# A change to a kernel

A Trainium2 kernel in Tile for eight cores. Each change is traced through the code before it is run; then its result is given, and at the end why.

## The inputs

From the reference program:

~~~python
kernel_name = 'mk_sandwich_d1_jaxref_r2_9a5a61'
~~~

The reference program's inputs, by name, type and shape, before any split over the cores:

~~~text
L0_attn_x: bfloat16 [2, 4096, 512]
L0_attn_w_qkv: bfloat16 [1536, 512]
L0_attn_w_proj: bfloat16 [512, 512]
L0_attn_b_proj: bfloat16 [512]
L0_ffn_Wq: bfloat16 [512, 512]
L0_ffn_Wk: bfloat16 [512, 512]
L0_ffn_Wv: bfloat16 [512, 512]
L0_ffn_Wqa: bfloat16 [512, 64]
L0_ffn_Wqb: bfloat16 [64, 512]
L0_ffn_Wka: bfloat16 [512, 64]
L0_ffn_Wkb: bfloat16 [64, 512]
L0_ffn_Wg1a: bfloat16 [512, 16]
L0_ffn_Wg1b: bfloat16 [16, 512]
L0_ffn_bg1: bfloat16 [512]
L0_ffn_Wg2a: bfloat16 [512, 16]
L0_ffn_Wg2b: bfloat16 [16, 512]
L0_ffn_bg2: bfloat16 [512]
L0_ffn_We: bfloat16 [512, 4]
L0_ffn_Wga: bfloat16 [512, 64]
L0_ffn_Wgb: bfloat16 [64, 512]
L0_ffn_norm_w: bfloat16 [64]
L0_ffn_Wo: bfloat16 [512, 512]
~~~

## The kernel

This version passes the check below.

~~~python
from concourse import mybir, bass
import concourse.tile as tile
from concourse.libnrt import get_dma_mask_from_physical, logical_to_physical_core_id
F = mybir.ActivationFunctionType
A = mybir.AluOpType
X = mybir.AxisListType
f32 = mybir.dt.float32
bf = mybir.dt.bfloat16
NCH = 8
P = 128
D = 512
GROUPS = [list(range(8))]
LN_EPS = 1e-5
ATT_EPS = 1.1920928955078125e-07
P_ATT = "L0_attn_"
P_FFN = "L0_ffn_"
def input_shard_spec():
    return {"L0_attn_x": ("core_a", ("core_b", "hbm"), None)}
def kernel(tc, ins, outs):
    nc = tc.nc
    v, s, g, pe, sy = nc.vector, nc.scalar, nc.gpsimd, nc.tensor, nc.sync
    out = outs[0]
    pid = nc.vector.partition_id()
    def order(prev, cur):
        if prev is not None:
            tc.add_manual_dep(
                cur.ins,
                prev.ins.name,
                mybir.DependencyInfo(mybir.DependencyClass.NoSync, mybir.DependencyReason.DATA),
                reason="psum group order",
            )
        return cur
    with tc.sbuf_pool(name="const", bufs=1) as cp, \
            tc.sbuf_pool(name="work", bufs=4) as wp, \
            tc.psum_pool(name="pmm", bufs=6) as pm, \
            tc.psum_pool(name="pacc", bufs=1) as pa:
        def mm(shape=(P, 512), dt=f32):
            return pm.tile(list(shape), dt, tag="mm", name="mm")
        def pipe(fn, n, lag=1, live=()):
            live, i, step = list(live), len(live), 0
            while live or i < n:
                if i < n and step % lag == 0:
                    live.append(fn(i))
                    i += 1
                step += 1
                keep = []
                for t in live:
                    try:
                        next(t)
                        keep.append(t)
                    except StopIteration:
                        pass
                live = keep
        def send_to(cc, sem, src_ap, dst_of, targets, acquire):
            for arm in tc.SwitchCoreId([mybir.EngineType.Pool], n=128):
                rank = arm.logical % 8
                def phys(r):
                    return logical_to_physical_core_id(arm.logical - rank + r) % 128
                for t in targets(rank):
                    cc.remote_dma(dst_of(rank), src_ap, remote_sem=sem, pid=phys(t) % 8, routing_id=arm.pa.rid,
                                  dma_engine_mask=get_dma_mask_from_physical(phys(rank), phys(t)))
                if not targets(rank):
                    cc.wait_entry_barrier(synchronizes=[])
                total = sum(bin(get_dma_mask_from_physical(phys(r), phys(rank))).count("1") for r in range(8) if rank in targets(r))
                if total:
                    cc.wait_inc(sem, total, acquire=acquire)
        early = tc.sbuf_pool(name="early", bufs=1)
        er = early.__enter__()
        xs = cp.tile([P, NCH, D], bf, name="xs")
        xv = ins["L0_attn_x"][0].rearrange("(c p) d -> p c d", p=P)
        wraw = er.tile([P, 16, D], bf, name="wraw")
        wqkv = ins["L0_attn_w_qkv"].rearrange("(o p) d -> p o d", p=P)
        def xload(i):
            sy.dma_start(out=xs[:, 2 * i:2 * i + 2, :], in_=xv[:, 2 * i:2 * i + 2, :])
        xload(0)
        sy.dma_start(out=wraw[:, 4:8, :], in_=wqkv[:, 4:8, :])
        sy.dma_start(out=wraw[:, 8:12, :], in_=wqkv[:, 8:12, :])
        for i in range(1, 4):
            xload(i)
        sy.dma_start(out=wraw[:, 0:4, :], in_=wqkv[:, 0:4, :])
        sy.dma_start(out=wraw[:, 12:16, :], in_=ins["L0_attn_w_proj"].rearrange("(o p) d -> p o d", p=P))
        def wload(name):
            t = cp.tile([P, 4, D], bf, name="w_" + name)
            sy.dma_start(out=t[:], in_=ins[P_FFN + name].rearrange("(k p) d -> p k d", p=P))
            return t
        wsm = cp.tile([P, 4, 260], bf, name="wsm")
        v.memset(wsm[:], 0.0)
        with nc.allow_non_contiguous_dma(reason="small weights"):
            for nm, c0, w in (("Wqa", 0, 64), ("Wka", 64, 64), ("Wga", 128, 64), ("Wg1a", 192, 16), ("Wg2a", 224, 16), ("We", 256, 4)):
                sy.dma_start(out=wsm[:, :, c0:c0 + w], in_=ins[P_FFN + nm].rearrange("(k p) d -> p k d", p=P))
        xT = cp.tile([P, 4, NCH * P], bf, name="xT")
        for c in range(2, NCH):
            sy.dma_start_transpose(out=xT[:, :, c * P:(c + 1) * P], in_=xs[:, c, :])
        wb = cp.tile([P, 5, D], bf, name="wb")
        v.memset(wb[:], 0.0)
        wbq, wbk, wbg, wbz1, wbz2 = [wb[:, i, :] for i in range(5)]
        sy.dma_start(out=wb[0:64, 0, :], in_=ins[P_FFN + "Wqb"][:])
        sy.dma_start(out=wb[64:128, 1, :], in_=ins[P_FFN + "Wkb"][:])
        sy.dma_start(out=wb[0:64, 2, :], in_=ins[P_FFN + "Wgb"][:])
        sy.dma_start(out=wb[64:80, 3, :], in_=ins[P_FFN + "Wg1b"][:])
        sy.dma_start(out=wb[80:81, 3, :], in_=ins[P_FFN + "bg1"][:].unsqueeze(0))
        sy.dma_start(out=wb[96:112, 4, :], in_=ins[P_FFN + "Wg2b"][:])
        sy.dma_start(out=wb[112:113, 4, :], in_=ins[P_FFN + "bg2"][:].unsqueeze(0))
        bpc = cp.tile([P, 4], bf, name="bpc")
        with nc.allow_non_contiguous_dma(reason="bias column"):
            sy.dma_start(out=bpc[:], in_=ins["L0_attn_b_proj"].rearrange("(k p) -> p k", p=P))
        bpr = cp.tile([1, D], bf, name="bpr")
        sy.dma_start(out=bpr[:], in_=ins["L0_attn_b_proj"][:].unsqueeze(0))
        nw = cp.tile([P, 1], bf, name="nw")
        sy.dma_start(out=nw[0:64, :], in_=ins[P_FFN + "norm_w"][:].unsqueeze(1))
        sy.dma_start(out=nw[64:128, :], in_=ins[P_FFN + "norm_w"][:].unsqueeze(1))
        wkv = cp.tile([P, 2, 4, D], bf, name="wkv")
        wq = wload("Wq")
        wo = wload("Wo")
        for i, nm in enumerate(("Wk", "Wv")):
            sy.dma_start(out=wkv[:, i], in_=ins[P_FFN + nm].rearrange("(k p) d -> p k d", p=P))
        ident = cp.tile([P, P], bf, name="ident")
        lmask = cp.tile([P, P], bf, name="lmask")
        tm = cp.tile([P, P], bf, name="tm")
        g.memset(ident[:], 1.0)
        g.affine_select(ident[:], ident[:], pattern=[[-1, P]], compare_op=A.is_equal, fill=0.0, base=0, channel_multiplier=1)
        g.memset(lmask[:], 1.0)
        g.affine_select(lmask[:], lmask[:], pattern=[[1, P]], compare_op=A.is_ge, fill=0.0, base=0, channel_multiplier=-1)
        g.memset(tm[:, 0:64], 1.0 / 16)
        g.affine_select(tm[:, 0:64], tm[:, 0:64], pattern=[[-1, 64]], compare_op=A.is_ge, fill=0.0, base=-1, channel_multiplier=1)
        g.memset(tm[64:128, 0:64], 0.0)
        g.memset(tm[:, 64:128], -1.0 / 16)
        g.affine_select(tm[:, 64:128], tm[:, 64:128], pattern=[[1, 64]], compare_op=A.is_ge, fill=0.0, base=64, channel_multiplier=-1)
        g.memset(tm[0:64, 64:128], 0.0)
        indh = cp.tile([P, 2], bf, name="indh")
        g.memset(indh[:], 0.0)
        g.memset(indh[0:64, 0:1], -1.0 / 16)
        g.memset(indh[64:128, 1:2], -1.0 / 16)
        bmask = cp.tile([P, 4], bf, name="bmask")
        g.memset(bmask[:], 0.0)
        for q in range(4):
            g.memset(bmask[32 * q:32 * q + 32, q:q + 1], 1.0)
        ones1 = cp.tile([1, P], bf, name="ones1")
        g.memset(ones1[:], 1.0)
        onesb = cp.tile([P, P], bf, name="onesb")
        v.memset(onesb[:], 1.0)
        selrow = cp.tile([P, P], bf, name="selrow")
        v.memset(selrow[:], 0.0)
        v.memset(selrow[0:1, 80:81], 1.0)
        v.memset(selrow[0:1, 112:113], 1.0)
        eps = cp.tile([P, 1], f32, name="eps")
        v.memset(eps[:], LN_EPS)
        hpow = cp.tile([P, 16], f32, name="hpow")
        v.memset(hpow[:, 0:8], -0.5)
        v.memset(hpow[:, 8:16], 0.5)
        def rsqrt(dst, var, n, scale=1.0, inv=None, pool=True):
            t = wp.tile([P, 8], f32, tag="rs_t", name="rs_t", bufs=8)
            if pool:
                v.tensor_scalar(t[:, 0:n], var, LN_EPS, None, op0=A.add)
                g.tensor_tensor(dst, t[:, 0:n], hpow[:, 0:n], op=A.pow)
                if inv is not None:
                    g.tensor_tensor(inv, t[:, 0:n], hpow[:, 8:8 + n], op=A.pow)
                return
            act(t[:, 0:n], var, F.Ln, bias=eps[:], scale=float(scale))
            act(dst, t[:, 0:n], F.Exp, scale=-0.5)
        def ln_stats(src, rs, pool=True):
            st = wp.tile([P, 6], f32, tag="ln_st", name="ln_st", bufs=8)
            mv = wp.tile([P, 2], f32, tag="ln_mv", name="ln_mv", bufs=8)
            v.bn_stats(st[:], src)
            v.bn_aggr(mv[:], st[:])
            rsqrt(rs, mv[:, 1:2], 1, pool=pool)
            return mv
        jk = er.tile([P, 4, D], bf, name="jk")
        wmean = er.tile([P, 12], f32, name="wmean")
        first = {}
        def centre(blk):
            for o in range(4):
                r = blk * 4 + o
                if blk == 0:
                    order(first["kk"], v.tensor_scalar(jk[:, o, :], wraw[:, r, :], 1.0 / D, 0.0, op0=A.mult, op1=A.add, accum_out=wmean[:, r:r + 1]))
                elif o < 3:
                    v.tensor_scalar(jk[:, o, :], wraw[:, r, :], 1.0 / D, 0.0, op0=A.mult, op1=A.add, accum_out=wmean[:, r:r + 1])
                else:
                    s.activation(jk[:, o, :], wraw[:, r, :], F.Copy, scale=1.0 / D, accum_out=wmean[:, r:r + 1])
            for o in range(4):
                r = blk * 4 + o
                v.tensor_scalar(wraw[:, r, :], wraw[:, r, :], wmean[:, r:r + 1], None, op0=A.subtract)
        wT = er.tile([P, 4, 2048], bf, name="wT")
        cnt = [0]
        def evac(o_, i_):
            cnt[0] += 1
            if cnt[0] % 2:
                s.copy(o_, i_)
            else:
                first["ev"] = v.tensor_copy(o_, i_)
        def wtrans(blk):
            for i in range(4):
                pt = mm((P, 512), bf)
                for o in range(4):
                    pe.transpose(pt[:, o * P:(o + 1) * P], wraw[:, blk * 4 + o, i * P:(i + 1) * P], ident[:])
                evac(wT[:, i, blk * 512:(blk + 1) * 512], pt[:])
        def transpose4(dst, src):
            pt = mm((P, 4, P), bf)
            for i in range(4):
                pe.transpose(pt[:, i, :], src[:, i * P:(i + 1) * P], ident[:])
            s.copy(dst, pt[:])
        cx0 = pa.tile([P, 2, 256], f32, tag="acc0", name="cx0")
        cx1 = pa.tile([P, 2, 256], f32, tag="acc1", name="cx1")
        cx = [cx0, cx1]
        vx_t = []
        for i in range(4):
            vx = er.tile([P, 4, 129], bf, name=f"vx{i}")
            g.memset(vx[:, :, 128:129], 1.0)
            vx_t.append(vx)
        sdA = cp.tile([P, NCH], f32, name="sdA")
        def x_stats(c):
            st = wp.tile([P, 6], f32, tag="ln_st", name="ln_st", bufs=8)
            mv = wp.tile([P, 2], f32, tag="ln_mv", name="ln_mv", bufs=8)
            rs = wp.tile([P, 1], f32, tag="ln_rs", name="ln_rs", bufs=8)
            order(first.get("ev"), v.bn_stats(st[:], xs[:, c, :]))
            v.bn_aggr(mv[:], st[:])
            rsqrt(rs[:], mv[:, 1:2], 1, inv=sdA[:, c:c + 1])
            return rs
        rs_first = []
        for c in range(2):
            transpose4(xT[:, :, c * P:(c + 1) * P], xs[:, c, :])
            rs_first.append(x_stats(c))
        for blk in (1, 2):
            centre(blk)
            wtrans(blk)
        prev = [None, None]
        lgA = cp.tile([P, NCH, 4], f32, name="lgA")
        def l1a(c):
            ts = slice(c * P, (c + 1) * P)
            if c > 1:
                rs = x_stats(c)
            else:
                rs = rs_first[c]
            if c == 3:
                centre(0)
                for o in range(4):
                    sy.dma_start_transpose(out=wT[:, :, o * P:(o + 1) * P], in_=wraw[:, o, :])
            yield
            yield
            kp = mm()
            for i in range(4):
                pe.matmul(kp[:], lhsT=xT[:, i, ts], rhs=wT[:, i, 512:1024], start=i == 0, stop=i == 3)
            kk = er.tile([P, D], bf, tag="kk", name="kk", bufs=4)
            kki = v.tensor_scalar(kk[:], kp[:], 0.0, rs[:], op0=A.max, op1=A.mult)
            first.setdefault("kk", kki)
            vp = mm()
            for i in range(4):
                pe.matmul(vp[:], lhsT=xT[:, i, ts], rhs=wT[:, i, 1024:1536], start=i == 0, stop=i == 3)
            vx = vx_t[c % 4]
            s.activation(vx[:, :, 0:128], vp[:].rearrange("p (a b) -> p a b", a=4), F.Copy, scale=rs[:])
            ep = mm((P, 4))
            for i in range(4):
                pe.matmul(ep[:], lhsT=xT[:, i, ts], rhs=wsm[:, i, 256:260], start=i == 0, stop=i == 3)
            v.tensor_copy(lgA[:, c, :], ep[:])
            yield
            for gi in range(4):
                m = pe.matmul(cx[gi // 2][:, gi % 2, 0:129], lhsT=kk[:, gi * P:(gi + 1) * P], rhs=vx[:, gi, :],
                              start=(c == 0 and gi % 2 == 0), stop=(c == NCH - 1), skip_group_check=True)
                prev[gi // 2] = order(prev[gi // 2], m)
            yield
        pipe(l1a, NCH, 1)
        w2p = mm((P, 7, 4))
        for cb in range(4):
            for ob_ in range(4):
                pe.matmul(w2p[:, cb, :], lhsT=wraw[:, 12 + ob_, cb * P:(cb + 1) * P], rhs=wsm[:, ob_, 256:260], start=ob_ == 0, stop=ob_ == 3)
        for i in range(4):
            pe.matmul(w2p[:, 4, :], lhsT=onesb[:], rhs=wsm[:, i, 256:260], start=i == 0, stop=i == 3)
        for i in range(4):
            pe.matmul(w2p[0:1, 5, :], lhsT=bpc[:, i:i + 1], rhs=wsm[:, i, 256:260], start=i == 0, stop=i == 3)
        w2f = cp.tile([P, 4, 4], f32, name="w2f")
        w2 = cp.tile([P, 4, 8], bf, name="w2")
        v.tensor_copy(w2f[:], w2p[:, 0:4, :])
        w2c = cp.tile([P, 4, 4], f32, name="w2c")
        swe = cp.tile([P, 4], f32, name="swe")
        v.tensor_copy(swe[:], w2p[:, 4, :])
        bwf = cp.tile([1, 4], f32, name="bwf")
        bw = cp.tile([1, 8], bf, name="bw")
        v.tensor_copy(bwf[:], w2p[0:1, 5, :])
        bwc = cp.tile([1, 4], f32, name="bwc")
        csend = cp.tile([P, 4, 33], bf, name="csend")
        for b in range(2):
            for q in range(4):
                v.tensor_copy(csend[32 * q:32 * q + 32, 2 * b:2 * b + 2, 0:32], cx[b][32 * q:32 * q + 32, :, 32 * q:32 * q + 32])
            v.tensor_copy(csend[:, 2 * b:2 * b + 2, 32:33], cx[b][:, :, 128:129])
        call = er.tile([P, 8, 132], bf, name="call")
        with tc.collective(replica_groups=GROUPS, shared_outs=[call[:]], sems=1) as cc:
            (recv,) = cc.sems
            inc = cc.remote_dma_broadcast_einops(call[:], csend[:].rearrange("p a b -> p (a b)"), remote_sem=recv, repeat="R p f -> S p R f")
            cc.wait_inc(recv, inc, acquire=[call[:]])
        nc.scalar.preload_act_table_set("softplus_and_others")
        qT = er.tile([P, 4, NCH * P], bf, name="qT")
        def qproj(h, gi):
            ts = slice(h * 512, (h + 1) * 512)
            qp = mm()
            for i in range(4):
                pe.matmul(qp[:], lhsT=wT[:, i, gi * P:(gi + 1) * P], rhs=xT[:, i, ts], start=i == 0, stop=i == 3)
            s.activation(qT[:, gi, ts], qp[:], F.Relu)
        wpm = er.tile([P, 4], f32, name="wpm")
        for i in range(4):
            pt = mm((P, 512), bf)
            for o in range(4):
                pe.transpose(pt[:, o * P:(o + 1) * P], wraw[:, 12 + o, i * P:(i + 1) * P], ident[:])
            s.activation(wT[:, i, 1536:2048], pt[:], F.Copy, accum_out=wpm[:, i:i + 1])
        s.activation(wpm[:], wpm[:], F.Copy, scale=-1.0 / D)
        for i in range(4):
            s.activation(wT[:, i, 1536:2048], wT[:, i, 1536:2048], F.Identity, bias=wpm[:, i:i + 1])
        bpm = er.tile([1, 1], f32, name="bpm")
        v.tensor_reduce(out=bpm[:], in_=bpr[:], op=A.add, axis=X.X)
        v.tensor_scalar(bpm[:], bpm[:], -1.0 / D, None, op0=A.mult)
        v.tensor_scalar(bpr[:], bpr[:], bpm[:], None, op0=A.add)
        for gi in range(4):
            qproj(0, gi)
        v.tensor_scalar(wq[:], wq[:], 0.125, None, op0=A.mult)
        v.tensor_scalar(wbq, wbq, 0.125, None, op0=A.mult)
        v.tensor_scalar(sdA[:], sdA[:], ATT_EPS, None, op0=A.mult)
        nwf = cp.tile([P, 1], f32, name="nwf")
        v.tensor_copy(nwf[:], nw[:])
        womean = er.tile([P, 4], f32, name="womean")
        for i in range(4):
            v.tensor_scalar(jk[:, i, :], wo[:, i, :], 1.0 / D, 0.0, op0=A.mult, op1=A.add, accum_out=womean[:, i:i + 1])
        for i in range(4):
            v.tensor_scalar(wo[:, i, :], wo[:, i, :], womean[:, i:i + 1], nwf[:], op0=A.subtract, op1=A.mult)
        with tc.high_priority():
            csum = cp.tile([P, 132], f32, name="csum")
            half = (pid // 4) * (4 * 132)
            v.tensor_reduce(out=csum[:], in_=call[:].rearrange("p r f -> p (r f)")[:, bass.ds(half, 528)].rearrange("p (r f) -> p f r", r=4), op=A.add, axis=X.X)
            bd = cp.tile([P, 4, 4, 33], bf, name="bd")
            for gi in range(4):
                v.tensor_tensor(bd[:, gi], csum[:].rearrange("p (a b) -> p a b", a=4)[:, gi:gi + 1, :].to_broadcast([P, 4, 33]),
                                bmask[:].unsqueeze(2).to_broadcast([P, 4, 33]), op=A.mult)
        g.tensor_tensor(w2c[:], wpm[:].unsqueeze(2).to_broadcast([P, 4, 4]), swe[:].unsqueeze(1).to_broadcast([P, 4, 4]), op=A.mult)
        g.tensor_tensor(w2f[:], w2f[:], w2c[:], op=A.add)
        g.tensor_copy(w2[:, :, 0:4], w2f[:])
        g.tensor_tensor(w2[:, :, 4:8], w2f[:], w2[:, :, 0:4], op=A.subtract)
        g.tensor_scalar(bwc[:], swe[0:1, :], bpm[:], None, op0=A.mult)
        g.tensor_tensor(bwf[:], bwf[:], bwc[:], op=A.add)
        g.tensor_copy(bw[:, 0:4], bwf[:])
        g.tensor_tensor(bw[:, 4:8], bwf[:], bw[:, 0:4], op=A.subtract)
        x1 = xs
        x3T = xT
        abs_ = cp.tile([P, 2, NCH * P], bf, name="abs")
        lgB = cp.tile([P, NCH, 8], f32, name="lgB")
        rs2 = cp.tile([P, NCH], f32, name="rs2")
        rs3 = cp.tile([P, NCH], f32, name="rs3")
        nbm = cp.tile([P, NCH], f32, name="nbm")
        sp1a = cp.tile([P, NCH, D], bf, name="sp1a")
        sp2a = cp.tile([P, NCH, D], bf, name="sp2a")
        sp1, sp2, tabl = [], [], []
        pre = None
        def act(*a_, **k_):
            return order(pre, s.activation(*a_, **k_))
        def l1b(c):
            ts = slice(c * P, (c + 1) * P)
            at = er.tile([P, D], bf, tag="at", name="at", bufs=4)
            for b in range(2):
                op = mm((P, 8, 33))
                for j in range(2):
                    gi = 2 * b + j
                    pe.matmul(op[:, 4 * j:4 * j + 4, :], lhsT=qT[:, gi, ts], rhs=bd[:, gi].rearrange("p a b -> p (a b)"), start=True, stop=True)
                z = wp.tile([P, 8], f32, tag="z", name="z")
                v.tensor_scalar(z[:], op[:, :, 32], sdA[:, c:c + 1], None, op0=A.add)
                v.reciprocal(z[:], z[:])
                v.tensor_tensor(at[:, b * 256:(b + 1) * 256].rearrange("p (a b) -> p a b", a=8), op[:, :, 0:32],
                                z[:].unsqueeze(2).to_broadcast([P, 8, 32]), op=A.mult)
            yield
            if c < 4:
                qproj(1, c)
            aT = er.tile([P, 4, P], bf, tag="aT", name="aT", bufs=8)
            transpose4(aT[:], at)
            yield
            yp = pa.tile([P, 512], f32, tag=f"acc{c % 2}", name="yp")
            pe.matmul(yp[:], lhsT=ones1[:], rhs=bpr[:], start=True, stop=False)
            for i in range(4):
                pe.matmul(yp[:], lhsT=aT[:, i, :], rhs=wT[:, i, 1536:2048], start=False, stop=i == 3)
            ssq = wp.tile([P, 1], f32, tag="ssq", name="ssq", bufs=8)
            sq2 = er.tile([P, D], bf, tag="yn", name="sq2", bufs=2)
            s.activation(sq2[:], yp[:], F.Square, accum_out=ssq[:])
            v.tensor_scalar(ssq[:], ssq[:], 1.0 / D, LN_EPS, op0=A.mult, op1=A.add)
            g.tensor_tensor(rs2[:, c:c + 1], ssq[:], hpow[:, 0:1], op=A.pow)
            yield
            v.scalar_tensor_tensor(x1[:, c, :], in0=yp[:], scalar=rs2[:, c:c + 1], in1=xs[:, c, :], op0=A.mult, op1=A.add)
            yield
            mv = ln_stats(x1[:, c, :], rs3[:, c:c + 1])
            v.tensor_scalar(nbm[:, c:c + 1], mv[:, 0:1], -1.0, None, op0=A.mult)
            xn = er.tile([P, D], bf, tag="kk", name="xn", bufs=4)
            v.tensor_scalar(xn[:], x1[:, c, :], mv[:, 0:1], rs3[:, c:c + 1], op0=A.subtract, op1=A.mult)
            yield
            transpose4(x3T[:, :, ts], xn)
            yield
            lp = mm((P, 264))
            pv = order(None, pe.matmul(lp[:, 256:264], lhsT=ones1[:], rhs=bw[:], start=True, stop=False, skip_group_check=True))
            for i in range(4):
                pv = order(pv, pe.matmul(lp[:, 256:264], lhsT=aT[:, i, :], rhs=w2[:, i, :], start=False, stop=i == 3, skip_group_check=True))
            for m_ in range(2):
                for i in range(4):
                    pv = order(pv, pe.matmul(lp[:, m_ * P:(m_ + 1) * P], lhsT=wsm[:, i, m_ * P:(m_ + 1) * P], rhs=x3T[:, i, ts], start=False, stop=(i == 3 and m_ == 0), skip_group_check=True))
            pv = order(pv, pe.matmul(lp[:, P:2 * P], lhsT=selrow[:], rhs=onesb[:], start=False, stop=True, skip_group_check=True))
            s.copy(abs_[:, :, ts], lp[:, 0:256].rearrange("p (a b) -> p a b", a=2))
            v.tensor_copy(lgB[:, c, :], lp[:, 256:264])
            yield
            for (lst, w_, nm) in ((sp1, wbz1, sp1a), (sp2, wbz2, sp2a)):
                zp = mm()
                pe.matmul(zp[:], lhsT=abs_[:, 1, ts], rhs=w_, start=True, stop=True)
                spt = nm[:, c, :]
                tabl.append(s.activation(spt, zp[:], F.Softplus, scale=-1.0))
                lst.append(spt)
            yield
        pipe(l1b, NCH, 1)
        abT = abs_[:, 0, :]
        smT = abs_[:, 1, :]
        early.__exit__(None, None, None)
        late = tc.sbuf_pool(name="late", bufs=1, reuse_waits="tile")
        dp = late.__enter__()
        ev0 = dp.tile([P, 8 * D], bf, name="ev0")
        g.memset(ev0[:, 0:3900], 0.0)
        g.memset(ev0[:, 0:3900].rearrange("p (a b) -> p a b", a=3)[:, :, 1280:1300], 1.0)
        f1 = tc.sbuf_pool(name="f1", bufs=1, reuse_waits="tile")
        fp = f1.__enter__()
        wk, wv = wkv[:, 0], wkv[:, 1]
        pre = nc.scalar.preload_act_table_set("natural_log_exp_and_others")
        for t in tabl:
            order(t, pre)
        lg = cp.tile([P, NCH, 4], f32, name="lg")
        v.tensor_tensor(lg[:], lgB[:, :, 0:4], lgB[:, :, 4:8], op=A.add)
        v.tensor_tensor(lg[:], lg[:], rs2[:].unsqueeze(2).to_broadcast([P, NCH, 4]), op=A.mult)
        v.tensor_tensor(lg[:], lg[:], lgA[:], op=A.add)
        lt_ = cp.tile([P, NCH, 4], f32, name="lt_")
        v.tensor_tensor(lt_[:], nbm[:].unsqueeze(2).to_broadcast([P, NCH, 4]), swe[:].unsqueeze(1).to_broadcast([P, NCH, 4]), op=A.mult)
        v.tensor_tensor(lg[:], lg[:], lt_[:], op=A.add)
        v.tensor_tensor(lg[:], lg[:], rs3[:].unsqueeze(2).to_broadcast([P, NCH, 4]), op=A.mult)
        lmx = cp.tile([P, NCH], f32, name="lmx")
        v.tensor_reduce(out=lmx[:], in_=lg[:], op=A.max, axis=X.X)
        oh = cp.tile([P, NCH, 4], f32, name="oh")
        v.tensor_tensor(oh[:], lg[:], lmx[:].unsqueeze(2).to_broadcast([P, NCH, 4]), op=A.is_equal)
        ld = cp.tile([P, NCH, 4], f32, name="ld")
        v.tensor_tensor(ld[:], lg[:], lmx[:].unsqueeze(2).to_broadcast([P, NCH, 4]), op=A.subtract)
        act(ld[:], ld[:], F.Exp)
        rw = cp.tile([P, NCH], f32, name="rw")
        v.tensor_reduce(out=rw[:], in_=ld[:], op=A.add, axis=X.X)
        v.reciprocal(rw[:], rw[:])
        ohb = cp.tile([P, NCH, 4], bf, name="ohb")
        v.tensor_copy(ohb[:], oh[:])
        rwoh = cp.tile([P, NCH, 4], bf, name="rwoh")
        v.tensor_tensor(rwoh[:], oh[:], rw[:].unsqueeze(2).to_broadcast([P, NCH, 4]), op=A.mult)
        ohh = cp.tile([P, NCH, 4, 2], bf, name="ohh")
        for h in range(2):
            v.tensor_scalar(ohh[:, :, :, h], oh[:], indh[:, h:h + 1], None, op0=A.mult)
        H = cp.tile([P, 20, 17], f32, name="H")
        v.memset(H[:, :, 16:17], 0.0)
        dd = cp.tile([P, 20, NCH], f32, name="dd")
        tme, m2 = [], []
        mkd = nc.dram_tensor("mkd", [1, NCH, 4, P], bf)
        S = dp.tile([P, NCH - 1, 1280], bf, name="S")
        send = cp.tile([P, 1300], bf, name="send")
        kg1T, kg2T, vs, last_exp = [], [], [], [None]
        def queries(ts):
            qp = mm((P, 4, P))
            pv = None
            for pr in range(4):
                for i in range(4):
                    pv = order(pv, pe.matmul(qp[:, pr, :], lhsT=wq[:, i, pr * P:(pr + 1) * P], rhs=x3T[:, i, ts], start=i == 0, stop=i == 3))
            return qp[:]
        kg2_i = {}
        EARLY = {(0, 2): [0], (1, 2): [1], (2, 2): [2], (6, 2): [3], (6, 3): [4], (7, 3): [5], (7, 4): [6]}
        def early_queries(c, seg):
            for e in EARLY.get((c, seg), []):
                es = slice(e * P, (e + 1) * P)
                s.copy(x3T[:, :, es], queries(es))
        def ph1(c):
            ts = slice(c * P, (c + 1) * P)
            kp = mm()
            for i in range(4):
                pe.matmul(kp[:], lhsT=x3T[:, i, ts], rhs=wk[:, i, :], start=i == 0, stop=i == 3)
            gm = mm()
            pe.matmul(gm[:], lhsT=tm[:], rhs=sp1[c], start=True, stop=True)
            eg = fp.tile([P, D], bf, tag="eg1", name="eg1", bufs=4)
            act(eg[:], gm[:], F.Exp, scale=-1.0)
            kg1 = fp.tile([P, D], bf, tag="kg1", name="kg1", bufs=8)
            v.tensor_tensor(kg1[:], kp[:], eg[:], op=A.mult)
            lp = mm((P, 8, 64))
            pe.matmul(lp[:], lhsT=abT[:, ts], rhs=wbk, start=True, stop=True)
            mx = wp.tile([P, 8], f32, tag="mx", name="mx")
            v.tensor_reduce(out=mx[:], in_=lp[:], op=A.max, axis=X.X)
            ls = fp.tile([P, 8, 64], f32, tag="ls", name="ls", bufs=4)
            s.copy(ls[:], lp[:])
            g.tensor_tensor(ls[:], ls[:], mx[:].unsqueeze(2).to_broadcast([P, 8, 64]), op=A.subtract)
            yield
            tp = mm((4, 2, P), bf)
            pe.transpose(tp[:, 0, :], ohb[:, c, :], ident[:])
            pe.transpose(tp[:, 1, :], rwoh[:, c, :], ident[:])
            oT = dp.tile([4, 2, P], bf, name=f"oT{c}")
            s.copy(oT[:], tp[:])
            sy.dma_start(out=mkd[0, c], in_=oT[:, 1, :])
            hp = mm((P, 20, 2))
            for pr in range(4):
                pe.matmul(hp[:, 4 * pr:4 * pr + 4, :], lhsT=sp2[c][:, pr * P:(pr + 1) * P], rhs=ohh[:, c].rearrange("p a b -> p (a b)"), start=True, stop=True)
                pe.matmul(hp[:, 16 + pr, :], lhsT=sp1[c][:, pr * P:(pr + 1) * P], rhs=indh[:], start=True, stop=True)
            v.tensor_copy(H[:, :, 2 * c:2 * c + 2], hp[:])
            Ep = mm((P, 2, P))
            pe.matmul(Ep[:], lhsT=oT[:, 0, :], rhs=oT[:].rearrange("p a b -> p (a b)"), start=True, stop=True)
            t = dp.tile([P, P], bf, tag="tme", name="tme", bufs=8)
            v.tensor_tensor(t[:], Ep[:, 0, :], tm[:], op=A.mult)
            tme.append(t)
            t = dp.tile([P, P], bf, tag="m2", name="m2", bufs=8)
            v.tensor_tensor(t[:], Ep[:, 1, :], lmask[:], op=A.mult)
            m2.append(t)
            vp = mm()
            for i in range(4):
                pe.matmul(vp[:], lhsT=x3T[:, i, ts], rhs=wv[:, i, :], start=i == 0, stop=i == 3)
            vt = dp.tile([P, D], bf, tag="vt", name="vt", bufs=8)
            s.copy(vt[:], vp[:])
            vs.append(vt)
            early_queries(c, 2)
            e1 = fp.tile([P, 8, 64], bf, tag="e1", name="e1", bufs=4)
            act(e1[:], ls[:], F.Exp)
            sm = wp.tile([P, 8], f32, tag="sm", name="sm", bufs=8)
            v.tensor_reduce(out=sm[:], in_=e1[:], op=A.add, axis=X.X)
            v.reciprocal(sm[:], sm[:])
            v.tensor_scalar(sm[:], sm[:], rw[:, c:c + 1], None, op0=A.mult)
            yield
            gm = mm()
            pe.matmul(gm[:], lhsT=tme[c][:], rhs=sp2[c], start=True, stop=True)
            eg = fp.tile([P, D], bf, tag="eg2", name="eg2", bufs=4)
            last_exp[0] = act(eg[:], gm[:], F.Exp, scale=-1.0)
            kg2u = fp.tile([P, 8, 64], bf, tag="kg2u", name="kg2u", bufs=4)
            v.tensor_tensor(kg2u[:], e1[:], eg[:].rearrange("p (a b) -> p a b", a=8), op=A.mult)
            kg2 = fp.tile([P, D], bf, tag="kg2", name="kg2", bufs=4)
            kg2_i[c] = g.tensor_tensor(kg2[:].rearrange("p (a b) -> p a b", a=8), kg2u[:], sm[:].unsqueeze(2).to_broadcast([P, 8, 64]), op=A.mult)
            t = dp.tile([P, 4, P], bf, tag="kg1T", name="kg1T", bufs=8)
            if c < 6:
                sy.dma_start_transpose(out=t[:], in_=kg1[:])
            else:
                transpose4(t[:], kg1)
            kg1T.append(t)
            early_queries(c, 3)
            vm = fp.tile([P, 8, 4, 64], bf, tag="vm", name="vm", bufs=3)
            v8 = vt[:].rearrange("p (a b) -> p a b", a=8)
            for e in range(2):
                v.tensor_scalar(vm[:, :, e, :], v8, oh[:, c, e:e + 1], None, op0=A.mult)
            act(vm[:, :, 2, :], v8, F.Copy, scale=oh[:, c, 2:3])
            g.tensor_tensor(vm[:, :, 3, :], v8, ohb[:, c, 3:4].unsqueeze(2).to_broadcast([P, 8, 64]), op=A.mult)
            yield
            t = dp.tile([P, 4, P], bf, tag="kg2T", name="kg2T", bufs=8)
            if c < 6:
                sy.dma_start_transpose(out=t[:], in_=kg2[:])
            else:
                transpose4(t[:], kg2)
            kg2T.append(t)
            w0 = pa.tile([P, 512], f32, tag="acc0", name="w0")
            w1 = pa.tile([P, 512], f32, tag="acc1", name="w1")
            wd = mm((P, 256))
            viaPE = c > 3
            if viaPE:
                pe.matmul(w0[:], lhsT=ident[:], rhs=S[:, c - 1, 0:512], start=True, stop=False, skip_group_check=True)
                pe.matmul(w1[:], lhsT=ident[:], rhs=S[:, c - 1, 512:1024], start=True, stop=False, skip_group_check=True)
                pe.matmul(wd[:], lhsT=ident[:], rhs=S[:, c - 1, 1024:1280], start=True, stop=False, skip_group_check=True)
            pw = None
            for h in range(8):
                pr, o = h // 2, 64 * (h % 2)
                w = (w0, w1)[pr // 2]
                pw = order(pw, pe.matmul(w[o:o + 64, (pr % 2) * 256:(pr % 2) * 256 + 256], lhsT=kg2[:, h * 64:h * 64 + 64],
                          rhs=vm[:, h].rearrange("p a b -> p (a b)"), start=(not viaPE and pr % 2 == 0), stop=True, skip_group_check=True))
                pw = order(pw, pe.matmul(wd[o:o + 64, pr * 64:pr * 64 + 64], lhsT=kg1[:, h * 64:h * 64 + 64],
                          rhs=vt[:, h * 64:h * 64 + 64], start=(not viaPE and pr == 0), stop=True, skip_group_check=True))
            dst = S[:, c, :] if c < NCH - 1 else send[:, 0:1280]
            v.tensor_tensor(dd[:, :, c], H[:, :, 2 * c + 1], H[:, :, 2 * c + 2], op=A.add)
            act(dd[:, :, c], dd[:, :, c], F.Exp)
            add = 0 < c <= 3
            if add:
                acc = fp.tile([P, 20, 64], f32, tag="sacc", name="sacc", bufs=2)
            for (w, a0, n) in ((w0, 0, 8), (w1, 8, 8), (wd, 16, 4)):
                if add:
                    v.tensor_tensor(acc[:, a0:a0 + n, :], w[:].rearrange("p (a b) -> p a b", b=64),
                                    S[:, c - 1, a0 * 64:(a0 + n) * 64].rearrange("p (a b) -> p a b", b=64), op=A.add)
                    continue
                v.tensor_tensor(dst[:, a0 * 64:(a0 + n) * 64].rearrange("p (a b) -> p a b", b=64),
                                w[:].rearrange("p (a b) -> p a b", b=64),
                                dd[:, a0:a0 + n, c:c + 1].to_broadcast([P, n, 64]), op=A.mult)
            early_queries(c, 4)
            if add:
                if c < 3:
                    yield
                order(kg2_i[c + 1] if c < 3 else None, (g if c < 3 else v).tensor_tensor(dst.rearrange("p (a b) -> p a b", b=64), acc[:], dd[:, :, c:c + 1].to_broadcast([P, 20, 64]), op=A.mult))
            yield
        pipe(ph1, NCH, 1)
        mkb = wkv[:].rearrange("p a b (c d) -> p (a b c) d", c=4).rearrange("p (c e) d -> p c e d", e=4)
        sy.dma_start(out=mkb, in_=mkd[:].to_broadcast([P, NCH, 4, P]))
        cum = cp.tile([P, 16, 20], f32, name="cum")
        v.tensor_reduce(out=cum[:, 15, :], in_=H[:], op=A.add, axis=X.X)
        act(send[:, 1280:1300], cum[:, 15, :], F.Exp)
        f1.__exit__(None, None, None)
        f2 = tc.sbuf_pool(name="f2", bufs=1, reuse_waits="tile")
        fp = f2.__enter__()
        evb = fp.tile([P, 2 * 8 * D], bf, name="evb")
        with tc.collective(replica_groups=GROUPS, shared_outs=[ev0[:]], sems=1) as cc:
            send_to(cc, cc.sems[0], send[:], lambda r: ev0[:, (r % 4) * 1300:(r % 4) * 1300 + 1300] if r % 4 < 3 else None,
                    lambda r: [r - r % 4 + t for t in (2, 3, 1) if t > r % 4], [ev0[:]])
        v.tensor_copy(cum[:, 0, :], H[:, :, 0])
        for i in range(1, 15):
            v.tensor_tensor(cum[:, i, :], cum[:, i - 1, :], H[:, :, i], op=A.add)
        pex = cp.tile([P, 15, 20], f32, name="pex")
        pexi = act(pex[:], cum[:, 0:15, :], F.Exp)
        Sin = dp.tile([P, 20, 64], bf, name="Sin")
        wgt = cp.tile([P, 20], f32, name="wgt")
        def incoming(after):
            with tc.high_priority():
                incoming_(after)
        def incoming_(after):
            def slot(i):
                return ev0[:, i * 1300:i * 1300 + 1280].rearrange("p (a b) -> p a b", b=64)
            def decay(i):
                return ev0[:, i * 1300 + 1280:i * 1300 + 1300]
            u = fp.tile([P, 20, 64], bf, tag="St", name="uS", bufs=3)
            order(after, v.tensor_tensor(wgt[:], decay(1), decay(2), op=A.mult))
            g.tensor_tensor(u[:], slot(1), decay(2).unsqueeze(2).to_broadcast([P, 20, 64]), op=A.mult)
            v.tensor_tensor(Sin[:], slot(0), wgt[:].unsqueeze(2).to_broadcast([P, 20, 64]), op=A.mult)
            v.tensor_tensor(Sin[:], Sin[:], slot(2), op=A.add)
            v.tensor_tensor(Sin[:], Sin[:], u[:], op=A.add)
        of = out.rearrange("b t d -> (b t) d").rearrange("(r c p) d -> c p r d", r=8, c=NCH, p=P)
        evd = nc.dram_tensor("evd", [8, P, D], bf)
        evd4 = nc.dram_tensor("evd4", [8, P, D], bf)
        evs = [evd[:], ev0[:]] + [evb[:, i * 8 * D:(i + 1) * 8 * D] for i in range(2)] + [evd4[:]]
        evs += [t[:].rearrange("p a b -> p (a b)") for t in (xT, sp1a, sp2a)]
        oc = []
        def open_round(j):
            outs_ = evs[0:5] if j == 0 else evs[5:]
            oc.append(tc.collective(replica_groups=GROUPS, shared_outs=outs_, sems=len(outs_), stream=f"out{j}"))
            oc.append(oc[-1].__enter__())
        def emit_piece(j):
            if j == 5:
                open_round(j)
            cc = oc[-1]
            sem = cc.sems[j if j < 5 else j - 5]
            if j in (0, 4):
                dst_of, whole = (lambda r: evs[j][r]), evs[j]
                landed, dst = evs[j][1:8], of[j].rearrange("p r d -> r p d")[1:8]
            else:
                dst_of, whole = (lambda r: evs[j][:, r * D:(r + 1) * D]), evs[j]
                landed, dst = evs[j].rearrange("p (r f) -> p r f", r=8)[:, 1:8, :], of[j][:, 1:8, :]
            send_to(cc, sem, xs[:, j, :], dst_of, lambda r: [0] if r else [], [whole])
            if j in (4, 7):
                oc[-2].__exit__(None, None, None)
            for arm in tc.SwitchCoreId([mybir.EngineType.SP], n=128):
                if arm.logical % 8 == 0:
                    sy.dma_start(out=of[j][:, 0, :], in_=xs[:, j, :])
                    sy.dma_start(out=dst, in_=landed)
        def ph2(c):
            ts = slice(c * P, (c + 1) * P)
            def entering():
                st = fp.tile([P, 20, 64], bf, tag="St", name="St", bufs=3)
                (g if c else v).tensor_tensor(st[:], Sin[:], pex[:, 2 * c, :].unsqueeze(2).to_broadcast([P, 20, 64]), op=A.mult)
                return st
            if c > 1:
                St = entering()
            qg = []
            for k, (spt, tmm) in enumerate(((sp1[c], tm), (sp2[c], tme[c]))):
                gT = mm((P, 4, P))
                for pr in range(4):
                    pe.matmul(gT[:, pr, :], lhsT=spt[:, pr * P:(pr + 1) * P], rhs=tmm[:], start=True, stop=True)
                eT = fp.tile([P, 4, P], bf, tag=f"eT{k}", name="eT", bufs=2)
                last_exp[0] = act(eT[:], gT[:], F.Exp)
                if k == 0:
                    qp = x3T[:, :, ts] if c < 7 else queries(ts)
                else:
                    qp = mm((P, 4, P))[:]
                    for pr in range(4):
                        pe.matmul(qp[:, pr, :], lhsT=wbq[:, pr * P:(pr + 1) * P], rhs=abT[:, ts], start=True, stop=True)
                t = fp.tile([P, 4, P], bf, tag=f"qg{k}", name="qg", bufs=3)
                v.tensor_tensor(t[:], qp, eT[:], op=A.mult)
                qg.append(t)
            yield
            qm = fp.tile([P, 4, 4, P], bf, tag="qm", name="qm", bufs=2)
            g.tensor_tensor(qm[:, 3], qg[1][:], mkb[:, c, 3:4, :].to_broadcast([P, 4, P]), op=A.mult)
            v.tensor_tensor(qm[:, 0:3], qg[1][:].unsqueeze(1).to_broadcast([P, 3, 4, P]), mkb[:, c, 0:3, :].unsqueeze(2).to_broadcast([P, 3, 4, P]), op=A.mult)
            am = [[None, None], [None, None]]
            for k, (kT, q_, msk) in enumerate(((kg1T[c], qg[0], lmask), (kg2T[c], qg[1], m2[c]))):
                aps = [mm((P, 4, P)), mm((P, 4, P))]
                for pr in range(4):
                    for par in range(2):
                        o = 64 * par
                        pe.matmul(aps[par][:, pr, :], lhsT=kT[o:o + 64, pr, :], rhs=q_[o:o + 64, pr, :], start=True, stop=True, tile_position=(o, 0))
                t = fp.tile([P, 2, 4, P], bf, tag=f"am{k}", name="am", bufs=2)
                src_ = fp.tile([P, 2, 4, P], bf, tag="amx", name="amx", bufs=2)
                for par in range(2):
                    s.copy(src_[:, par], aps[par][:])
                    am[k][par] = t[:, par]
                am_last = v.tensor_tensor(t[:].rearrange("p a b d -> p (a b) d"), src_[:].rearrange("p a b d -> p (a b) d"), msk[:].unsqueeze(1).to_broadcast([P, 8, P]), op=A.mult)
            if c == 0:
                incoming(am_last)
            if c <= 1:
                St = entering()
            yield
            Sl = S[:, c - 1, :].rearrange("p (a b) -> p a b", b=64) if c else None
            ss = wp.tile([P, 8], f32, tag="ss", name="ss")
            ops_ = [pa.tile([P, 4, 64], f32, tag=f"acc{par}", name="op") for par in range(2)]
            pv = None
            for pr in range(4):
                for e in range(5):
                    for par in range(2):
                        o = 64 * par
                        lt = qg[0][o:o + 64, pr, :] if e == 4 else qm[o:o + 64, e, pr, :]
                        rt = St[o:o + 64, 16 + pr, :] if e == 4 else St[o:o + 64, pr * 4 + e, :]
                        if c:
                            rl = Sl[o:o + 64, 16 + pr, :] if e == 4 else Sl[o:o + 64, pr * 4 + e, :]
                            pv = order(pv, pe.matmul(ops_[par][:, pr, :], lhsT=lt, rhs=rl, start=(pr == 0 and e == 0), stop=False, tile_position=(o, 0), skip_group_check=True))
                        pv = order(pv, pe.matmul(ops_[par][:, pr, :], lhsT=lt, rhs=rt, start=(not c and pr == 0 and e == 0), stop=False, tile_position=(o, 0), skip_group_check=True))
            for pr in range(4):
                for par in range(2):
                    h = 2 * pr + par
                    for k in range(2):
                        pv = order(pv, pe.matmul(ops_[par][:, pr, :], lhsT=am[k][par][:, pr, :], rhs=vs[c][:, h * 64:h * 64 + 64], start=False, stop=(pr == 3 and k == 1), skip_group_check=True))
            os_ = fp.tile([P, 4, 2, 64], bf, tag="os", name="os", bufs=2)
            for par in range(2):
                s.copy(os_[:, :, par, :], ops_[par][:])
            yield
            if c == 0:
                open_round(0)
            o8 = os_[:].rearrange("p a b d -> p (a b) d")
            sq = fp.tile([P, 8, 64], bf, tag="sq", name="sq", bufs=1)
            v.tensor_tensor(sq[:], o8, o8, op=A.mult)
            v.tensor_reduce(out=ss[:], in_=sq[:], op=A.add, axis=X.X)
            rr = wp.tile([P, 8], f32, tag="rr", name="rr")
            rsqrt(rr[:], ss[:], 8, scale=1.0 / 64, pool=False)
            ob = fp.tile([P, 8, 64], bf, tag="ob", name="ob", bufs=3)
            v.tensor_tensor(ob[:], o8, sg[c][:].rearrange("p (a d) -> p a d", a=8), op=A.mult)
            yield
            (g if c < NCH - 2 else v).tensor_tensor(ob[:], ob[:], rr[:].unsqueeze(2).to_broadcast([P, 8, 64]), op=A.mult)
            oTt = fp.tile([P, 4, P], bf, tag="aT", name="oTt", bufs=2)
            transpose4(oTt[:], ob[:].rearrange("p a d -> p (a d)"))
            yield
            yp = mm()
            for i in range(4):
                pe.matmul(yp[:], lhsT=oTt[:, i, :], rhs=wo[:, i, :], start=i == 0, stop=i == 3)
            rsF = wp.tile([P, 1], f32, tag="rsF", name="rsF")
            ssq = wp.tile([P, 1], f32, tag="ssq", name="ssq", bufs=8)
            sq2 = fp.tile([P, D], bf, tag="yn", name="sq2", bufs=1)
            act(sq2[:], yp[:], F.Square, accum_out=ssq[:])
            rsqrt(rsF[:], ssq[:], 1, scale=1.0 / D, pool=False)
            yield
            v.scalar_tensor_tensor(xs[:, c, :], in0=yp[:], scalar=rsF[:], in1=x1[:, c, :], op0=A.mult, op1=A.add)
            if c < 4:
                yield
            emit_piece(c)
            yield
        with tc.manual_schedule(engines={mybir.EngineType.Pool}):
            c0, c1 = ph2(0), ph2(1)
            next(c0)
            next(c1)
            next(c0)
            sg, tabl2 = [], []
            for c in range(NCH):
                ts = slice(c * P, (c + 1) * P)
                gp = mm()
                pe.matmul(gp[:], lhsT=smT[:, ts], rhs=wbg, start=True, stop=True)
                t = dp.tile([P, D], bf, tag="sg", name="sg", bufs=8)
                tabl2.append(order(pexi, order(last_exp[0], s.activation(t[:], gp[:], F.Silu))))
                sg.append(t)
            pre2 = nc.scalar.preload_act_table_set("natural_log_exp_and_others")
            for t in tabl2:
                order(t, pre2)
            pre = pre2
            pipe(ph2, NCH, 1, live=[c0, c1])
        f2.__exit__(None, None, None)
        late.__exit__(None, None, None)
~~~

## The check

Each version is built for the chip and then run in the instruction-level simulator with its race detector on. The run must end, and the outputs must be finite and agree with the reference within bounds. A version can fail by a data race, a semaphore race, a deadlock, NaN or inf, wrong values, a read of memory that it has not written, or a refusal by the build. The simulator fills memory that was never written with NaN and refuses most reads of bytes that still belong to an earlier tile. Tile gives a tile its slot at its first write; tiles of one tag take their slots in the order in which the code first writes them, while other ready work may be reordered; a deadlock over slots is found when the kernel is built.

## Change 1, to the kernel above

~~~diff
--- before.py
+++ after.py
@@ -363,7 +363,7 @@
                 v.tensor_tensor(at[:, b * 256:(b + 1) * 256].rearrange("p (a b) -> p a b", a=8), op[:, :, 0:32],
                                 z[:].unsqueeze(2).to_broadcast([P, 8, 32]), op=A.mult)
             yield
-            if c < 4:
+            if c < 3:
                 qproj(1, c)
             aT = er.tile([P, 4, P], bf, tag="aT", name="aT", bufs=8)
             transpose4(aT[:], at)
@@ -738,7 +738,7 @@
             rsqrt(rsF[:], ssq[:], 1, scale=1.0 / D, pool=False)
             yield
             v.scalar_tensor_tensor(xs[:, c, :], in0=yp[:], scalar=rsF[:], in1=x1[:, c, :], op0=A.mult, op1=A.add)
-            if c < 4:
+            if c < 3:
                 yield
             emit_piece(c)
             yield
~~~

### Trace

1. Hunk one, in `l1b`: `if c < 4:` becomes `if c < 3:` before `qproj(1, c)`. It touches PSUM tag "mm" (one tile fewer), `wT` columns `gi*P` as lhsT, `xT` columns 512:1024, and the write `qT[:, gi, 512:1024]`. Hunk two, in `ph2`: `if c < 4: yield` becomes `if c < 3: yield` before `emit_piece(c)`. It touches the order in which `emit_piece(3)` and its neighbours are traced, with the semaphore `cc.sems[3]`, `evs[3]` and `xs[:, 3, :]`.

2. Who writes `qT`? It is allocated as `qT = er.tile([P, 4, NCH * P], bf, name="qT")`, 4 x 1024 bf16 elements per partition. `qproj(h, gi)` writes `qT[:, gi, h*512:(h+1)*512]` through `s.activation(qT[:, gi, ts], qp[:], F.Relu)`. The calls are `for gi in range(4): qproj(0, gi)`, which fill columns 0:512 for gi 0 to 3, and `qproj(1, c)` inside `l1b`, which fills columns 512:1024 for gi = c.

3. Trips after the change: c=0 writes gi 0, c=1 writes gi 1, c=2 writes gi 2; c=3 to c=7 write nothing. So `qT[:, 3, 512:1024]` gets no write from `qproj`. Does any other line write it? Every other printed use of `qT` is the read in `l1b`: `lhsT=qT[:, gi, ts]`. No memset covers it.

4. Who reads it? In `l1b(c)`, b=1, j=1 gives gi=3, with `ts = slice(c*P, (c+1)*P)`. For c=0 to 3 the columns are 0:512, written by `qproj(0, 3)`. For c=4 the read is `qT[:, 3, 512:640]`, never written under that name. The same goes for c=5, 6, 7 up to column 1024.

5. Could the timing in `pipe` have mattered to the other gi? With lag 1, `l1b(i)` starts at step i, and its second segment, holding `qproj(1, i)`, runs at step i+1. `live` is walked oldest first, so at step 3 `l1b(2)` runs segment two and gi 2 is written; at step 4 `l1b(3)` runs its segment two before `l1b(4)` runs its first segment. In the version before, that is where gi 3 would be written, just ahead of the first read. With the change only that write is absent; gi 0, 1, 2 are in place for c=4.

6. What lies in those bytes? `qT` is a tile of pool `early` with `bufs=1`, under its own tag, and its first write is `qproj(0, 0)`. The pool is entered near the start and closed after `l1b`, so no earlier tile of this pool shares the slot by tag: `xs` and the others in `cp` are separate, and no pool was released before `early` opened. The bytes are therefore fresh SBUF, which the simulator fills with NaN.

7. How does that show first: as a refused read or as NaN on the way? The check names both: memory never written is filled with NaN, and a refusal is stated for bytes still belonging to an earlier tile. Here there is no earlier tile, so the matmul for c=4, gi=3 takes NaN as its stationary operand. `op[:, 4:8, :]` becomes NaN, then `z`, then `at`, and `transpose4(aT[:], at)` moves it into `aT` for chunks 4 to 7. `yp`, `rs2` and `x1` follow, and the output would be NaN. The cause is a read of unwritten memory, and that category names the access itself, which precedes any output value. Tile tracks dependencies by access history; a partly written tile builds, since the tile has other writers.

8. Hunk two, by hand. For c=3 the segment with `scalar_tensor_tensor(xs[:, 3, :], ...)` now runs straight into `emit_piece(3)`, as c=4 to 7 already do. Do pieces swap order? `ph2(2)` has its extra yield and emits one segment after its final write; `ph2(3)` starts one pipe step later than `ph2(2)`. So both emit in the same step, and `live` runs `ph2(2)` first: piece 2 precedes piece 3. Piece 4 comes one step later. Round 0 opens in `ph2(0)` and closes at `j in (4, 7)` through `oc[-2].__exit__`; `j == 5` opens the second round after that. The order 0 to 7 holds.

9. Does the moved piece 3 send before its data? `send_to(cc, sem, xs[:, j, :], ...)` reads what the preceding instruction wrote, and Tile tracks that dependency. `evs[3]` is `evb[:, 4096:8192]`, with its own semaphore index 3, so no increment is shared with another piece. Pool is under `manual_schedule`, so the position of the send in the Pool stream shifts. The wait `cc.wait_inc(sem, total, ...)` on core 0 counts the same sends from the seven peers, which run the same code. That hunk closes.

10. Weighing: the missing `qproj(1, 3)` leaves `qT[:, 3, 512:1024]` unwritten on every schedule, and `l1b(4)` reads it in its matmul with gi=3. Nothing else found competes. The failure forecast is a read of memory never written, met at that matmul; NaN in the output is the same fault seen later, and is the second possibility.

Verdict before the run: it reads memory that it has not written, or goes out of bounds (chance of passing: 2 in 100).

### Result

The version read memory that it had not written, or went out of bounds.

~~~text
concourse.bass_interp.WorkerFailure: Worker process crashed during simulation: 1 (exit code 1), 2 (exit code 1), 3 (exit code 1), 4 (exit code 1), 5 (exit code 1), 6 (exit code 1), 7 (exit code 1), 8 (exit code 1)
Worker 1 raised RuntimeError: Attempt to read data for sbuf tensor qT_607 (id: 85) accessed memory that's uninitialized
(The other workers' errors are in this exception's `raised`, and on stderr.)
~~~

## Trying a fix

Step 3 found it: `if c < 3:` drops `qproj(1, 3)`, the sole writer of `qT[:, 3, 512:1024]`. The message's tensor `qT_607` is that tile, read uninitialized by `l1b(4)`. The guard line itself is the fault, so only it is restored; the shortened yield in `ph2` stays.

~~~diff
--- before.py
+++ after.py
@@ -364,5 +364,5 @@
                                 z[:].unsqueeze(2).to_broadcast([P, 8, 32]), op=A.mult)
             yield
-            if c < 3:
+            if c < 4:
                 qproj(1, c)
             aT = er.tile([P, 4, P], bf, tag="aT", name="aT", bufs=8)
~~~

With `c < 4`, all four groups of columns 512:1024 are written, group 3 just before `l1b(4)` first reads it. PSUM use in `l1b` returns to that of the passing kernel. What remains untested is `emit_piece(3)` one segment earlier: piece 2 still precedes it, its send follows the write of `xs[:, 3, :]`, and `cc.sems[3]` keeps its own count. A fault hidden there is possible but unlikely. Chance of passing: 93 in 100.

The patched version passed the check.

The run confirms that restoring the guard before `qproj(1, c)` clears the refusal; the patched version was not run on a chip. The patch cures the fault and gives up hunk one. Hunk two stays and passed together with it. The cause's "read uninitialized by `l1b(4)`" is an inference from trace order, since the message names no instruction. Calling `qproj(1, 3)` too in `l1b(2)`'s second segment would write the gap while keeping the narrower guard; that variant was not run.

## Why change 1 failed

The lhsT or rhs of a plain (non-transpose) `pe.matmul` needs an earlier write to the same bytes, through the same tile. The rule comes from the check, and the message bears it out. Writes to other columns or other gi of the same tile do not count. Before the change the four trips of the guarded call matched the four gi that `l1b` reads, and the last of them was traced in `l1b(3)` ahead of the first segment of `l1b(4)`.

A chip would be harmed, by the code: one head group's queries for chunks 4 to 7 would be whatever SBUF held, and they flow through `at`, `yp` and `x1` to the output. Not run on a chip.

The trace in hindsight. The forecast was right. Steps 3 and 4 decided it and hold. Step 7 is false where it says that the matmul takes NaN as its stationary operand and passes it on to the output: the run refused the read itself. Its naming of the cause stands, and step 10 rightly kept NaN in the output as only the second possibility. Step 6's view that `qT` lies on fresh bytes rests on the allocator, which is not printed, but the message says uninitialized. Step 8's order holds on a recount: `ph2(2)` and `ph2(3)` emit in the same pipe step, the older first. The patched version keeps `if c < 3:` before `emit_piece(c)` and passed, which agrees with steps 8 and 9.

To carry over. When a guard on a call that fills one index of a tile per loop trip is narrowed, list which index each remaining trip writes and compare it with every index that is read afterwards, in a later trip or outside the loop.
